# A change to a kernel

A Trainium2 kernel in raw Bass. Each change is traced through the code before it is run; then its result is given, and at the end why.

## The inputs

From the reference program:

~~~python
kernel_name = 'mk_perceiver_d1_seqx_r8_e1b402'
~~~

The reference program's inputs, by name, type and shape:

~~~text
x: float32 [4, 128, 128]
ctx_1024: float32 [4, 2048, 128]
fside_BxSxS2_0: float32 [4, 128, 2048]
mask_Bx1x1xS2_ff0: float32 [4, 1, 1, 2048]
L0_xattn_Wq: float32 [4, 128, 16, 64]
L0_xattn_Wk: float32 [4, 128, 16, 64]
L0_xattn_Wv: float32 [4, 128, 16, 64]
L0_xattn_Wo: float32 [4, 16, 64, 128]
L0_xattn_Wth: float32 [4, 1, 32]
L0_xattn_bth: float32 [4, 32]
L0_xattn_Wto: float32 [4, 32, 1]
L0_xattn_bto: float32 [4, 1]
L0_xattn_Wf1: float32 [4, 128, 512]
L0_xattn_bf1: float32 [4, 512]
L0_xattn_Wf2: float32 [4, 512, 128]
L0_xattn_bf2: float32 [4, 128]
L0_attn_Wq: float32 [16, 128, 8]
L0_attn_bq: float32 [16, 8]
L0_attn_Wk: float32 [16, 128, 8]
L0_attn_bk: float32 [16, 8]
L0_attn_Wv: float32 [16, 128, 8]
L0_attn_bv: float32 [16, 8]
L0_attn_Wo: float32 [128, 128]
L0_attn_bo: float32 [128]
L0_ffn_gate_w: float32 [8, 128]
L0_ffn_w1: float32 [8, 128, 512]
L0_ffn_b1: float32 [8, 512]
L0_ffn_w2: float32 [8, 512, 128]
L0_ffn_b2: float32 [8, 128]
~~~

## The kernel

This version passes the check below. Parts that the changes do not touch are left out, as marked.

~~~python
import math
from contextlib import ExitStack
import concourse.bass as bass
from concourse import mybir
F32 = mybir.dt.float32
F16 = mybir.dt.float16
ALU = mybir.AluOpType
ACT = mybir.ActivationFunctionType
AX = mybir.AxisListType
B, F, D = 4, 128, 128
T = 2048
L, NH, HD = 4, 16, 64
# ... lines 13 to 21 stand in the diff
Q_UP = 64.0
LN_EPS = 1e-5
NE = 8
SH, SK = 16, 8
NEG = -1.0e9
HIGH = 3.0e38
PROB_UP = 14 * math.log(2.0)
FIRST, MID, LAST = 0, 1, 2
SMALL = {
    FIRST: {0: "v", 2: "v", 4: "v", 5: "a", 7: "a", 8: "v", 9: "a", 11: "a", 12: "v", 13: "a", 15: "a"},
    MID: {0: "v", 1: "v", 2: "v", 3: "v", 4: "v", 5: "a", 6: "v", 7: "a", 8: "v", 9: "a", 10: "a",
          11: "a", 12: "v", 13: "a", 14: "v", 15: "a"},
    LAST: {0: "v", 1: "v", 3: "v", 5: "a", 6: "v", 7: "a", 9: "a", 10: "a", 11: "a", 13: "a", 14: "v",
           15: "a", 17: "v", 19: "v", 20: "v", 21: "a", 22: "v"},
}
QUERY_SLOTS = (4, 8, 12, 0)
LAST_SLOTS = 23
def small_count(kind, s, slot, who="av"):
    def n(k, upto=99):
        return sum(1 for j, w in SMALL[k].items() if w in who and j <= upto)
    if kind == FIRST:
        return n(FIRST, slot)
    if kind == MID:
        return (s - 1) * n(MID) + (n(FIRST) + n(MID, slot))
    return n(FIRST) + (STEPS - 2) * n(MID) + n(LAST, slot)
def by_engine(kind, s, slot):
    own = [j for j in SMALL[kind] if j < slot]
    if own:
        j = max(own)
        return SMALL[kind][j], small_count(kind, s, j, SMALL[kind][j])
    if kind == FIRST:
        return None, 0
    w = SMALL[MID][15]
    return w, small_count(kind, s, -1, w)
def perceiver(nc, a, out):
# ... lines 57 to 59 left out
    parts_dram = nc.dram_tensor("ctx_parts", (B, 128, 2, NB, 128), F16, kind="Internal").ap()
# ... lines 61 to 64 left out
    with ExitStack() as top:
        def sem(name):
            return top.enter_context(nc.semaphore(name))
        def sbuf(ctx, name, shape, dtype=F32):
            return ctx.enter_context(nc.sbuf_tensor(name, shape, dtype))
        def psum(ctx, name, shape):
            return ctx.enter_context(nc.psum_tensor(name, shape, F32))
        x_all = sbuf(top, "x_all", [128, B, D])
        ident = sbuf(top, "ident", [128, 128])
        ones = sbuf(top, "ones", [128, 128])
        half = sbuf(top, "half", [128, 3])
# ... lines 76 to 79 left out
        with ExitStack() as mem:
            cross_attention(nc, a, top, mem, sem, sbuf, psum, locals())
        with ExitStack() as mem:
            self_attention_and_experts(nc, a, out, top, mem, sem, sbuf, psum, locals())
def cross_attention(nc, a, top, mem, sem, sbuf, psum, g_):
    x_all, ident, ones, half = g_["x_all"], g_["ident"], g_["ones"], g_["half"]
    stats, moments, dev, rdev = g_["stats"], g_["moments"], g_["dev"], g_["rdev"]
    score_dram, value_dram, x_dram = g_["score_dram"], g_["value_dram"], g_["x_dram"]
    ctx_dram, side_dram, mask_dram = g_["ctx_dram"], g_["side_dram"], g_["mask_dram"]
    parts_dram = g_["parts_dram"]
    ctx_t = sbuf(mem, "ctx_t", [128, 2, B * T], F16)
    side = sbuf(mem, "side", [128, 2 * T])
    ctx_h = sbuf(mem, "ctx_h", [128, 2, 2, NB, 128], F16)
    q_t = sbuf(mem, "q_t", [128, 2, NH, 128], F16)
# ... lines 94 to 100 stand in the diff
    x_t = sbuf(mem, "x_t", [128, 128])
    x_n = sbuf(mem, "x_n", [128, 128])
    mask_loaded, mask_ready = sem("mask_loaded"), sem("mask_ready")
    consts, parts_out = sem("consts"), sem("parts_out")
    prologue(nc, a, mem, sem, sbuf, psum, {**g_, **locals()})
    probs = sbuf(mem, "probs", [128, 2, T])
    part = sbuf(mem, "part", [128, 2, 2, T], F16)
    probs_t = sbuf(mem, "probs_t", [128, 2, 2, NB, 2, 128], F16)
    mix_t = sbuf(mem, "mix_t", [128, 256])
    y_acc = sbuf(mem, "y_acc", [128, 2, 128])
    y_part = sbuf(mem, "y_part", [128, 2, 2, 128])
    x_mid = sbuf(mem, "x_mid", [128, 128])
    f_n = sbuf(mem, "f_n", [128, 128])
    f_t = sbuf(mem, "f_t", [128, 128])
    hid_t = sbuf(mem, "hid_t", [128, FILT])
    wf1 = sbuf(mem, "wf1", [128, FILT])
    wf2 = sbuf(mem, "wf2", [128, FC, 128])
    bf2 = sbuf(mem, "bf2", [1, 128])
    tops = sbuf(mem, "tops", [128, 2])
    negmax = sbuf(mem, "negmax", [128, 2])
    sums = sbuf(mem, "sums", [128, NH])
    rsum = sbuf(mem, "rsum", [128, NH])
    mom = sbuf(mem, "mom", [128, 2, 2])
    st = sbuf(mem, "st", [128, 2, 6])
# ... lines 125 to 143 stand in the diff
    mixing = sem("mixing")
    mix_out = sem("mix_out")
    small = sem("small")
    small_out_a, small_out_v = sem("small_out_a"), sem("small_out_v")
    upper_ready = sem("upper_ready")
    rsum_ready, y_added, base_ready = sem("rsum_ready"), sem("y_added"), sem("base_ready")
    xn_ready = sem("xn_ready")
    fn_ready = sem("fn_ready")
    mom_ready = sem("query_moments"), sem("ffn_moments")
    sd_ready = sem("query_sd"), sem("ffn_sd")
    dve_step = sem("dve_step")
    w_score_in, w_value_in = sem("w_score_in"), sem("w_value_in")
    ctx_next, ffn_in = sem("ctx_next"), sem("ffn_in")
    def at(s, per, off):
        return s * per + off
# ... lines 159 to 176 stand in the diff
            if kind != FIRST and (s - 1) % B == 0:
                lay = (s - 1) // B
                sp.wait_ge(small, small_count(kind, s, -1))
                sp.dma_start(wf1[:, :], a["L0_xattn_Wf1"][lay]).then_inc(ffn_in, 16)
                sp.dma_start(wf2[:, :, :], a["L0_xattn_Wf2"][lay].rearrange("(c p) d -> p c d", p=128)).then_inc(ffn_in, 16)
                sp.dma_start(bf2[:, :], a["L0_xattn_bf2"][lay:lay + 1, :]).then_inc(ffn_in, 16)
            if kind == MID and (s + 1) % B == 0:
                sp.wait_ge(small, small_count(kind, s, 0))
                sp.dma_start(w_score[:, :, :], score_dram[(s + 1) // B]).then_inc(w_score_in, 16)
            if s + 2 < STEPS:
                if kind != FIRST:
                    sp.wait_ge(unit_ready, at(s, UNITS, 0))
                sp.dma_start(side[:, par * T:(par + 1) * T], side_dram[(s + 2) % B]).then_inc(side_next, 16)
# ... lines 190 to 196 stand in the diff
                    sp.wait_ge(small, small_count(kind, s, 3))
# ... lines 198 to 225 stand in the diff
        def base(s):
            pool.wait_ge(y_added, at(s, 5, 5))
# ... lines 228 to 257 stand in the diff
                root(1, s + 1)
        steps(body)
    @block.tensor
    def _(pe):
        def take_small(kind, s, slot):
# ... lines 263 to 323 stand in the diff
                pe.wait_ge(w_score_in, 16 * ((s + 1) // B))
            if j == 4:
                pe.wait_ge(small_out_v, small_count(kind, s, 2, "v"))
            for i in range(4):
                mm = pe.matmul(ps_m[:, i * 128:(i + 1) * 128], w_score[:, 4 * group + i, :], x_t[:, :],
                               start=True, stop=True)
            mm.then_inc(small, 1)
        def small_product(kind, s, j):
            if j not in SMALL[kind]:
                return
            take_small(kind, s, j)
            if j % 2 == 1 and j < 20:
                project(kind, s, j)
            elif j == 0:
                queries(kind, s, j, 3)
            elif j in (4, 8, 12):
                queries(kind, s, j, j // 4 - 1)
            elif j == 2:
                pe.wait_ge(xn_ready, at(s, 1, 1))
                pe.transpose(ps_m[:, 0:128], x_n[:, :], ident[:, :]).then_inc(small, 1)
            elif j in (6, 20):
                pe.wait_ge(fn_ready, s + (j == 20))
                pe.transpose(ps_m[:, 0:128], f_n[:, :], ident[:, :]).then_inc(small, 1)
            elif j in (10, 21):
                pe.wait_ge(ffn_in, 48 * ((s - 1 + (j == 21)) // B + 1))
                pe.wait_ge(small_out_v, small_count(kind, s, 6 if j == 10 else 20, "v"))
                for c in range(FC):
                    mm = pe.matmul(ps_m[:, c * 128:(c + 1) * 128], wf1[:, c * 128:(c + 1) * 128], f_t[:, :],
                                   start=True, stop=True)
                mm.then_inc(small, 1)
            elif j in (14, 22):
                pe.wait_ge(small_out_a, small_count(kind, s, 10 if j == 14 else 21, "a"))
                for c in range(FC):
                    pe.matmul(ps_m[:, 0:128], hid_t[:, c * 128:(c + 1) * 128], wf2[:, c, :], start=c == 0, stop=False)
                pe.matmul(ps_m[:, 0:128], ones[0:1, :], bf2[0:1, :], start=False, stop=True).then_inc(small, 1)
# ... lines 359 to 390 stand in the diff
            elif p >= 3:
                act.wait_ge(y_added, at(s, 5, p - 2))
            dst = y_part[:, p % 2, :, :] if p else y_acc[:, :, :]
# ... lines 394 to 434 stand in the diff
        done = [0]
        def chain(ins):
            ins.then_inc(dve_step, 1)
            done[0] += 1
        def settle():
            dve.wait_ge(dve_step, done[0])
        def normalise(w, src, dst, ready):
            chain(dve.tensor_scalar(rs[:, w:w + 1], sd[:, w:w + 1], NORM_EPS, None, ALU.add))
            settle()
            chain(dve.reciprocal(rs[:, w:w + 1], rs[:, w:w + 1]))
            settle()
            dve.tensor_scalar(dst[:, :], src, mom[:, w, 0:1], rs[:, w:w + 1],
                              ALU.subtract, ALU.mult).then_inc(ready, 1)
        def moments_of(w, rows):
            chain(dve.bn_stats(st[:, w, :], rows))
            settle()
# ... lines 451 to 460 stand in the diff
            if kind == FIRST and m == 0:
# ... lines 462 to 469 stand in the diff
            if i == 0:
                dve.wait_ge(small, small_count(kind, s, j))
                if p == 6:
                    dve.wait_ge(base_ready, at(s, 2, 0) if j < NH else at(s, 2, 2))
                else:
                    dve.wait_ge(small_out_v, small_count(kind, s, j - 2, "v"))
                dve.wait_ge(rsum_ready, at(s, 4, (j - 5) // 4 + 1))
            else:
                settle()
            ins = dve.scalar_tensor_tensor(out=x_mid[:, :], in0=ps_m[:, i * 128:(i + 1) * 128],
                                           scalar=rsum[:, 2 * p + i:2 * p + i + 1],
                                           in1=x_mid[:, :], op0=ALU.mult, op1=ALU.add)
            if i == 0:
# ... lines 483 to 515 stand in the diff
                    moments_of(0, x_all[:, (s + 2) % B, :])
                if kind == FIRST and j == 1:
                    dve.wait_ge(sd_ready[0], 1)
                    normalise(0, x_all[:, 1, :], x_n, xn_ready)
                if j == 13 and s + 1 < STEPS - 1:
                    dve.wait_ge(sd_ready[0], s + 2)
                    normalise(0, x_all[:, (s + 2) % B, :], x_n, xn_ready)
# ... lines 523 to 553 stand in the diff
    stats, moments, dev, rdev = v["stats"], v["moments"], v["dev"], v["rdev"]
    ctx_t, side, ctx_h, q_t, w_score, w_value = (v[n] for n in ("ctx_t", "side", "ctx_h", "q_t", "w_score", "w_value"))
    bias, mask, gw_all = v["bias"], v["mask"], v["gw_all"]
    x_t, x_n, bf1_t = v["x_t"], v["x_n"], v["bf1_t"]
    mask_loaded, mask_ready = v["mask_loaded"], v["mask_ready"]
# ... lines 559 to 561 left out
    with ExitStack() as tmp:
        raw = sbuf(tmp, "raw", [128, 2, 4 * NH * HD])
        ctx_n = sbuf(tmp, "ctx_n", [128, NB, 128])
        bias_sum = sbuf(tmp, "bias_sum", [128, T])
        first_unit = sbuf(tmp, "first_unit", [128, 2, T])
        w_t = sbuf(tmp, "w_t", [128, 3, NH // 2, 128])
        bf1_rows = sbuf(tmp, "bf1_rows", [L * FC, 128])
        ps = psum(tmp, "ps_pro", [128, 8, 512])
# ... lines 570 to 595 left out
        def _(sp):
            def store(i):
                for w, dst in enumerate((score_dram, value_dram)):
                    for c in range(4):
                        emptied(sp, where[("merge", i, w, c)])
                    sp.dma_start(dst[L - 1 - i], (w_score, w_value)[w][:, :, :]).then_inc(merged_out[w], 16)
            gw = gw_all[:, :].rearrange("p (l n) -> p l n", l=L)
            for n, name in enumerate(("Wth", "bth", "Wto")):
                src = a["L0_xattn_" + name]
                if name == "Wth":
                    src = src.rearrange("l i k -> l (i k)")
                elif name == "Wto":
                    src = src.rearrange("l k i -> l (k i)")
                sp.dma_start(gw[:, :, n * K:(n + 1) * K], src.unsqueeze(0).to_broadcast([128, L, K])).then_inc(gw_in, 16)
            for l in range(L):
                sp.dma_start(gw[:, l, 3 * K:3 * K + 1], a["L0_xattn_bto"][l:l + 1, :].to_broadcast([128, 1])).then_inc(gw_in, 16)
            sp.dma_start(side[:, 0:T], v["side_dram"][0]).then_inc(side_in[0], 16)
            sp.dma_start(x_all[:, :, :], v["x_dram"]).then_inc(x_in, 16)
            sp.dma_start(mask[:, :], v["mask_dram"][0:1, :].to_broadcast([128, T])).then_inc(mask_loaded, 16)
            sp.dma_start(bf1_rows[:, :], a["L0_xattn_bf1"].rearrange("l (c p) -> (l c) p", p=128)).then_inc(bf1_in, 16)
            for i in range(L):
# ... lines 617 to 623 left out
                if i >= 1:
                    sp.wait_ge(filled, where[("turn_c", i - 1, 0, 3)] + 1)
                    sp.wait_ge(lower_ctx, i)
                    sp.dma_start(parts_dram[B - i], ctx_h[:, 0, :, :, :]).then_inc(parts_out, 16)
                sp.dma_start(ctx_n[:, :, :], v["ctx_dram"][B - 1 - i]).then_inc(ctx_in, 16)
                if i == 1:
                    sp.wait_ge(mask_used, 1)
                    sp.dma_start(mask[:, :], v["mask_dram"][1:2, :].to_broadcast([128, T])).then_inc(mask_loaded, 16)
                    sp.dma_start(side[:, T:2 * T], v["side_dram"][1]).then_inc(side_in[1], 16)
# ... lines 633 to 635 left out
            sp.dma_start(parts_dram[0], ctx_h[:, 0, :, :, :]).then_inc(parts_out, 16)
# ... lines 637 to 641 left out
        def _(pool):
            pool.memset(ident[:, :], 0.0).then_inc(consts, 1)
            pool.memset(ones[:, :], 1.0).then_inc(consts, 1)
            pool.memset(half[:, 0:1], 0.5).then_inc(consts, 1)
            pool.memset(half[:, 1:2], -0.5).then_inc(consts, 1)
            pool.memset(half[:, 2:3], Q_UP).then_inc(consts, 1)
# ... lines 648 to 651 left out
            def add_bto(n):
                pool.wait_ge(mask_loaded, 16 * (n + 1))
                pool.tensor_scalar(mask[:, :], mask[:, :], gw_all[:, 3 * K:3 * K + 1], Q_UP,
                                   ALU.add, ALU.mult).then_inc(mask_ready, 1)
            def split_ctx(i):
# ... lines 657 to 659 left out
                pool.tensor_copy(ctx_h[:, 0, 0, :, :], ctx_n[:, :, :]).then_inc(upper_ctx, 1)
# ... lines 661 to 673 left out
        def _(pe):
            pe.wait_ge(consts, 6)
            for n, (what, i, w, c) in enumerate(fills):
# ... lines 677 to 679 left out
                if what == "turn_w":
                    if (w, c) == (0, 0):
                        pe.wait_ge(raw_in[i % 2], 64 * (i // 2 + 1))
                    for k in range(4):
                        lo = w * 1024 + (4 * c + k) * 128
# ... lines 685 to 690 left out
                elif what == "merge":
# ... lines 692 to 694 left out
                    odd, part = c // 2, c % 2
                    rows_ = slice(64 * odd, 64 * odd + 64)
                    for k in range(4):
                        pair = 4 * part + k
# ... lines 699 to 719 left out
        def empty(eng, n, vector):
# ... lines 721 to 724 left out
            if what == "turn_w":
# ... lines 726 to 729 left out
                dst, src = w_t[:, w, 4 * c:4 * c + 4, :], bank.rearrange("p (k f) -> p k f", k=4)
            elif what == "turn_c":
                lo = (B - 1 - i) * T + c * 512
                dst, src = ctx_t[:, int(vector), lo:lo + 512], bank
                upper = ctx_t[:, 0, lo:lo + 512]
            elif what == "merge":
                if i >= 1:
                    eng.wait_ge(merged_out[w], 16 * i)
                odd, part = c // 2, c % 2
                dst = (w_score, w_value)[w][:, :, :].rearrange("p (m two) d -> p m two d", two=2)[:, 4 * part:4 * part + 4, odd, :]
                src = bank.rearrange("p (k f) -> p k f", k=4)
            elif what == "turn_b":
                dst, src = bf1_t[:, :], bank[:, 0:L * FC]
            elif what == "turn_x":
                dst, src = x_t[:, :], bank[:, 0:128]
            else:
                dst, src = q_t[:, int(vector), 4 * c:4 * c + 4, :], bank.rearrange("p (k f) -> p k f", k=4)
# ... lines 747 to 761 left out
        def _(act):
# ... lines 763 to 765 left out
            for k in range(K):
                if k >= 2:
                    act.wait_ge(first_added, k - 1)
                act.activation(first_unit[:, k % 2, :], side[:, 0:T], ACT.Relu, scale=gw_all[:, k:k + 1],
                               bias=gw_all[:, K + k:K + k + 1]).then_inc(first_unit_ready, 1)
# ... lines 771 to 774 left out
        def _(dve):
            n_own = [0]
            def own(ins):
# ... lines 778 to 820 left out
def self_attention_and_experts(nc, a, out, top, mem, sem, sbuf, psum, v):
    x_all, ident, ones, half = v["x_all"], v["ident"], v["ones"], v["half"]
# ... lines 823 to 843 left out
    index = sbuf(mem, "index", [128, B, NE])
# ... lines 845 to 1080 left out
        def normalise(ready):
            for b in range(B):
                dve.tensor_scalar(xn[:, b, :], x_all[:, b, :], moments[:, b, 0:1], rdev[:, b:b + 1],
                                  ALU.subtract, ALU.mult).then_inc(ready, 1)
# ... lines 1085 to 1213 left out
~~~

## The check

Each version is built for the chip and then run in the instruction-level simulator with its race detector on. The run must end, and the outputs must be finite and agree with the reference within bounds. A version can fail by a data race, a semaphore race, a deadlock, NaN or inf, wrong values, a read of memory that it has not written, or a refusal by the build. The simulator fills memory that was never written with NaN and refuses most reads of bytes that still belong to an earlier tile.

## Change 1, to the kernel above

~~~diff
--- before.py
+++ after.py
@@ -13,9 +13,12 @@
 K = 32
 FILT = 512
 NB = T // 128
-UNITS = 2 * K
-BY_TENSOR = tuple(4 * j for j in range(NH) if j % 4)
-NDIAG = len(BY_TENSOR) // 2
+UNITS = K
+PAIRS = NH // 2
+BY_TENSOR = tuple(2 * j + 1 for j in range(NH - 1))
+QUARTERS = len(BY_TENSOR)
+REST = T - 512
+MIX_LAG = 7
 FC = FILT // 128
 STEPS = L * B
 NORM_EPS = 1e-6
@@ -94,7 +97,7 @@
     w_score = sbuf(mem, "w_score", [128, NH, 128])
     w_value = sbuf(mem, "w_value", [128, NH, 128])
     bias = sbuf(mem, "bias", [128, 2, T])
-    unit = sbuf(mem, "unit", [128, 4, T // 2])
+    unit = sbuf(mem, "unit", [128, 2, T])
     mask = sbuf(mem, "mask", [128, T])
     gw_all = sbuf(mem, "gw_all", [128, L * 4 * K])
     bf1_t = sbuf(mem, "bf1_t", [128, L * FC])
@@ -125,19 +128,19 @@
     sd = sbuf(mem, "sd", [128, 2])
     rs = sbuf(mem, "rs", [128, 2])
     pace = sbuf(mem, "pace", [128, 4])
-    diag = sbuf(mem, "diag", [128, NDIAG, 128])
-    ps_s = psum(mem, "ps_s", [128, T])
-    ps_g = psum(mem, "ps_g", [128, T // 2])
+    diag = sbuf(mem, "diag", [128, QUARTERS, 128])
+    ps_s = psum(mem, "ps_s", [128, T // 2])
+    ps_g = psum(mem, "ps_g", [128, T])
     ps_u = psum(mem, "ps_u", [128, 512])
     ps_m = psum(mem, "ps_m", [128, 512])
     unit_ready, bias_added = sem("unit_ready"), sem("bias_added")
-    diag_ready, opened = sem("diag_ready"), sem("opened")
+    diag_ready, opened, quarter_added = sem("diag_ready"), sem("opened"), sem("quarter_added")
     scored = sem("scored")
     taken = sem("taken")
     max_ready = sem("max_ready")
     exp_ready = sem("exp_ready")
     upper_part = sem("upper_part")
-    lower_part = sem("lower_part")
+    lower_first, lower_part = sem("lower_first"), sem("lower_part")
     upper_turned = sem("upper_turned_even"), sem("upper_turned_odd")
     lower_turned = sem("lower_turned_even"), sem("lower_turned_odd")
     side_next = sem("side_next")
@@ -159,18 +162,31 @@
     def gw(s, col):
         lo = s // B * 4 * K + col
         return gw_all[:, lo:lo + 1]
+    def kind_of(s):
+        return FIRST if s == 0 else LAST if s == STEPS - 1 else MID
     def steps(body):
         for s in range(STEPS):
-            body(FIRST if s == 0 else LAST if s == STEPS - 1 else MID, s, s % 2)
+            body(kind_of(s), s, s % 2)
     def slots(kind):
         return range(LAST_SLOTS if kind == LAST else NH)
+    def leaving(kind, s, j):
+        out = []
+        if j <= NH and (j or kind != FIRST):
+            out.append((kind, s, j - 1) if j else (kind_of(s - 1), s - 1, NH - 1))
+        if j > NH:
+            out.append((kind, s, j))
+        return [(k2, s2, j2) for k2, s2, j2 in out if j2 in SMALL[k2]]
     block = mem.enter_context(nc.Block())
     @block.sync
     def _(sp):
         def turn(kind, s, j, lower):
-            if not lower and (kind != FIRST or j >= 4):
-                sp.wait_ge(mixing, at(s, NH, j // 2 * 2 - 2))
-            sp.wait_ge(lower_part if lower else upper_part, at(s, NH, j + 1))
+            if lower:
+                sp.wait_ge(lower_first, at(s, NH, j + 1))
+                sp.wait_ge(lower_part, at(s, NH, j + 1))
+            else:
+                if kind != FIRST or j >= 4:
+                    sp.wait_ge(mixing, at(s, PAIRS, j // 2 - 1))
+                sp.wait_ge(upper_part, at(s, NH, j + 1))
             sp.dma_start_transpose(probs_t[:, (j // 2) % 2, lower, :, j % 2, :], part[:, j % 2, lower, :]).then_inc(
                 (lower_turned if lower else upper_turned)[j % 2], 16)
         def body(kind, s, par):
@@ -190,7 +206,7 @@
             for j in range(NH):
                 turn(kind, s, j, 0)
                 if j == 8 and s + 2 < STEPS:
-                    sp.wait_ge(bias_added, at(s, UNITS, K + 1))
+                    sp.wait_ge(bias_added, at(s, UNITS, 1))
                     b2 = (s + 2) % B
                     sp.dma_start(mask[:, :], mask_dram[b2:b2 + 1, :].to_broadcast([128, T])).then_inc(mask_loaded, 16)
                 if j == 3 and kind != FIRST and s % B == 0:
@@ -198,28 +214,30 @@
                     sp.dma_start(w_value[:, :, :], value_dram[s // B]).then_inc(w_value_in, 16)
                 if j == 5 and kind != LAST:
                     if kind != FIRST:
-                        sp.wait_ge(mixing, at(s, NH, 0))
+                        sp.wait_ge(mixing, at(s, PAIRS, 0))
                     sp.dma_start(ctx_h[:, 1 - par, :, :, :], parts_dram[(s + 1) % B]).then_inc(ctx_next, 16)
                 turn(kind, s, j, 1)
         steps(body)
     @block.gpsimd
     def _(pool):
-        def parts_of(kind, s, j):
+        def upper_of(kind, s, j):
             if kind != FIRST or j >= 2:
                 pool.wait_ge(upper_turned[j % 2], at(s, 8 * NH, 16 * (j // 2)))
             pool.wait_ge(exp_ready, at(s, NH, j + 1))
             pool.tensor_copy(part[:, j % 2, 0, :], probs[:, j % 2, :]).then_inc(upper_part, 1)
+        def lower_of(kind, s, j):
             pool.wait_ge(upper_part, at(s, NH, j + 1))
             if kind != FIRST or j >= 2:
                 pool.wait_ge(lower_turned[j % 2], at(s, 8 * NH, 16 * (j // 2)))
-            pool.tensor_tensor(part[:, j % 2, 1, :], probs[:, j % 2, :], part[:, j % 2, 0, :],
-                               ALU.subtract).then_inc(lower_part, 1)
+            for lo, done in ((0, lower_first), (T // 2, lower_part)):
+                hi = lo + T // 2
+                pool.tensor_tensor(part[:, j % 2, 1, lo:hi], probs[:, j % 2, lo:hi], part[:, j % 2, 0, lo:hi],
+                                   ALU.subtract).then_inc(done, 1)
         def root(w, n):
             pool.wait_ge(mom_ready[w], n)
             pool.tensor_tensor(sd[:, w:w + 1], mom[:, w, 1:2], half[:, 0:1], ALU.pow).then_inc(sd_ready[w], 1)
         def add_pair(s, p):
-            kind = FIRST if s == 0 else LAST if s == STEPS - 1 else MID
-            pool.wait_ge(small_out_a, small_count(kind, s, 5 + 2 * p, "a"))
+            pool.wait_ge(small_out_a, small_count(kind_of(s), s, 5 + 2 * p, "a"))
             if s or p > 1:
                 pool.wait_ge(y_added, at(s, 5, p - 1))
             pool.tensor_tensor(y_acc[:, :, :], y_acc[:, :, :], y_part[:, p % 2, :, :], ALU.add).then_inc(y_added, 1)
@@ -228,30 +246,32 @@
             pool.tensor_tensor(x_mid[:, :], y_acc[:, 0, :], y_acc[:, 1, :], ALU.add).then_inc(base_ready, 1)
             pool.wait_ge(base_ready, at(s, 2, 1))
             pool.tensor_tensor(x_mid[:, :], x_mid[:, :], x_all[:, s % B, :], ALU.add).then_inc(base_ready, 1)
+        def diagonal(s, n):
+            pool.tensor_tensor(diag[:, n, :], ident[:, :], gw(s + 1, 2 * K + BY_TENSOR[n]).to_broadcast([128, 128]),
+                               ALU.mult).then_inc(diag_ready, 1)
         def body(kind, s, par):
+            if kind == FIRST:
+                for n in range(QUARTERS):
+                    diagonal(0, n)
+                root(0, 1)
             for j in range(NH):
-                if j == 0 and kind == FIRST:
-                    root(0, 1)
                 if j == 11 and s + 1 < STEPS - 1:
                     root(0, s + 2)
                 if j == 0 and kind != FIRST:
                     add_pair(s - 1, 5)
                     base(s - 1)
-                if j == 0 and kind != LAST and (kind == FIRST or (s + 1) % B == 0):
-                    if kind != FIRST:
-                        pool.wait_ge(bias_added, at(s, UNITS, 0))
-                    for n in range(NDIAG):
-                        ins = pool.tensor_tensor(diag[:, n, :], ident[:, :],
-                                                 gw(s + 1, 2 * K + BY_TENSOR[n]).to_broadcast([128, 128]), ALU.mult)
-                    ins.then_inc(diag_ready, 1)
+                if kind == MID and s + 2 < STEPS and (s + 2) % B == 0 and j >= 1:
+                    pool.wait_ge(quarter_added, at(s, QUARTERS, j))
+                    diagonal(s + 1, j - 1)
                 if j in (8, 10, 12, 14):
                     add_pair(s, (j - 6) // 2)
-                parts_of(kind, s, j)
+                upper_of(kind, s, j)
+                if j == 4 and kind != FIRST:
+                    root(1, s)
+                lower_of(kind, s, j)
                 if j == 10 and s + 2 < STEPS:
                     pool.wait_ge(mask_loaded, at(s, 16, 48))
                     pool.tensor_scalar(mask[:, :], mask[:, :], gw(s + 2, 3 * K), Q_UP, ALU.add, ALU.mult).then_inc(mask_ready, 1)
-                if j == 3 and kind != FIRST:
-                    root(1, s)
             if kind == LAST:
                 add_pair(s, 5)
                 base(s)
@@ -263,61 +283,64 @@
             who, n = by_engine(kind, s, slot)
             if who is not None:
                 pe.wait_ge(small_out_a if who == "a" else small_out_v, n)
-        def scores(kind, s, j):
-            if j == 12:
+        def scores(kind, s, j, h):
+            if h == 0 and j == 12:
                 pe.wait_ge(small_out_v, small_count(kind, s, 0, "v"))
-            elif j % 4 == 0 and kind != FIRST:
-                pe.wait_ge(small_out_v, small_count(FIRST if s == 1 else MID, s - 1, j + 4, "v"))
+            elif h == 0 and j % 4 == 0 and kind != FIRST:
+                pe.wait_ge(small_out_v, small_count(kind_of(s - 1), s - 1, j + 4, "v"))
             bcol = (s % B) * T
-            for h in range(2):
-                if not (kind == FIRST and j == 0):
-                    pe.wait_ge(taken, at(s, 2 * NH, 2 * j - 1 + h))
-                for q_part, c_part, c in ((0, 0, 0), (0, 1, 0), (0, 0, 1), (0, 1, 1), (1, 0, 0), (1, 0, 1)):
-                    lo = (2 * h + c) * 512
-                    mm = pe.matmul(ps_s[:, lo:lo + 512], q_t[:, q_part, j, :],
-                                   ctx_t[:, c_part, bcol + lo:bcol + lo + 512],
-                                   start=(q_part, c_part) == (0, 0), stop=q_part == 1)
-                mm.then_inc(scored, 1)
-        def mix(kind, s, step, j, i):
-            lower = j % 2 == 1
-            head = j - 3 if lower else j - 4
-            par = (head // 2) % 2
-            own = step if head >= 0 else 1 - step
-            if i == 0:
-                if lower:
-                    for odd in range(2):
-                        pe.wait_ge(upper_turned[odd], at(s, 8 * NH, 16 * (head // 2 + 1)))
-                        pe.wait_ge(lower_turned[odd], at(s, 8 * NH, 16 * (head // 2 + 1)))
-                    if kind != FIRST or head >= 2:
-                        pe.wait_ge(mix_out, at(s, NH // 2, head // 2))
-                    if kind != FIRST and j == 3:
-                        pe.wait_ge(ctx_next, at(s, 16, 0))
-            for k in (2 * i, 2 * i + 1):
-                k += 0 if lower else NB // 2
+            if kind == LAST and h == 1:
+                pe.wait_ge(bias_added, at(s, UNITS, 0))
+                dst = ps_g
+            else:
+                dst = ps_s
+            if kind == LAST and j:
+                pe.wait_ge(taken, at(s, 2 * NH, 2 * j - 1 + h))
+            elif not (kind == FIRST and j == 0 and h == 0) and not (kind == LAST and h):
+                pe.wait_ge(taken, at(s, 2 * NH, 2 * j + h))
+            for q_part, c_part, c in ((0, 0, 0), (0, 1, 0), (0, 0, 1), (0, 1, 1), (1, 0, 0), (1, 0, 1)):
+                lo = (2 * h + c) * 512
+                mm = pe.matmul(dst[:, c * 512:(c + 1) * 512], q_t[:, q_part, j, :],
+                               ctx_t[:, c_part, bcol + lo:bcol + lo + 512],
+                               start=(q_part, c_part) == (0, 0), stop=q_part == 1)
+            mm.then_inc(scored, 1)
+        def mix(kind, s, t):
+            n, q = (32 * s + t - MIX_LAG) // 4, (32 * s + t - MIX_LAG) % 4
+            if n < 0 or n >= PAIRS * STEPS:
+                return
+            of, pair = n // PAIRS, n % PAIRS
+            if q == 0:
+                for odd in range(2):
+                    pe.wait_ge(upper_turned[odd], at(of, 8 * NH, 16 * (pair + 1)))
+                    pe.wait_ge(lower_turned[odd], at(of, 8 * NH, 16 * (pair + 1)))
+                if n >= 2:
+                    pe.wait_ge(mix_out, n - 1)
+                if of and pair == 0:
+                    pe.wait_ge(ctx_next, at(of, 16, 0))
+            out = ps_u[:, n % 2 * 256:(n % 2 + 1) * 256]
+            for k in range(4 * q, 4 * q + 4):
                 for c_part, p_part in ((0, 0), (0, 1), (1, 0)):
-                    mm = pe.matmul(ps_u[:, 0:256], ctx_h[:, own, c_part, k, :],
-                                   probs_t[:, par, p_part, k, :, :].rearrange("p h f -> p (h f)"),
+                    mm = pe.matmul(out, ctx_h[:, of % 2, c_part, k, :],
+                                   probs_t[:, pair % 2, p_part, k, :, :].rearrange("p h f -> p (h f)"),
                                    start=k == 0 and (c_part, p_part) == (0, 0), stop=k == NB - 1 and c_part == 1)
-            if i == 3:
+            if q == 3:
                 mm.then_inc(mixing, 1)
-        def add_unit(kind, s, m):
-            half, k = m // K, m % K
-            if half == 0 and k == BY_TENSOR[0]:
-                pe.wait_ge(diag_ready, (s + 1) // B + 1)
+        def add_quarter(s, j):
+            if s == 0 or (s + 1) % B == 0:
+                pe.wait_ge(diag_ready, QUARTERS * ((s + 1) // B) + j + 1)
+            m = BY_TENSOR[j]
             pe.wait_ge(unit_ready, at(s, UNITS, m + 1))
             pe.wait_ge(bias_added, at(s, UNITS, m))
-            for lo in (0, 512):
-                mm = pe.matmul(ps_g[:, lo:lo + 512], diag[:, BY_TENSOR.index(k), :], unit[:, m % 4, lo:lo + 512],
-                               start=False, stop=True, skip_group_check=True)
-            mm.then_inc(bias_added, 1)
+            pe.matmul(ps_g[:, REST:T], diag[:, j, :], unit[:, m % 2, REST:T],
+                      start=False, stop=True, skip_group_check=True).then_inc(quarter_added, 1)
         def project(kind, s, j):
-            head = j - 5
-            pe.wait_ge(mix_out, at(s, NH // 2, head // 2 + 1))
+            head = (j - 5) % NH
+            pe.wait_ge(mix_out, at(s, PAIRS, (j - 5) // 2 + 1))
             if kind != FIRST and j == 5:
                 pe.wait_ge(w_value_in, 16 * (s // B))
             for i in range(2):
                 mm = pe.matmul(ps_m[:, i * 128:(i + 1) * 128], mix_t[:, i * 128:(i + 1) * 128],
-                               w_value[:, (head + i) % NH, :], start=True, stop=True)
+                               w_value[:, head + i, :], start=True, stop=True)
             mm.then_inc(small, 1)
         def queries(kind, s, j, group):
             if kind == MID and j == 4:
@@ -359,32 +382,35 @@
         def body(kind, s, par):
             for j in slots(kind):
                 if j < NH:
-                    scores(kind, s, j)
-                    if kind != LAST and 4 * j in BY_TENSOR:
-                        add_unit(kind, s, 4 * j)
-                for i in range(4):
-                    if (kind != FIRST or j >= 3) and j <= NH + 2:
-                        mix(kind, s, par, j, i)
-                    if i == 1:
-                        small_product(kind, s, j)
-        for lo in (0, 512):
-            mm = pe.matmul(ps_g[:, lo:lo + 512], ident[:, :], w_value[:, 0:4, :].rearrange("p n d -> p (n d)"),
-                           start=True, stop=True)
-        mm.then_inc(opened, 1)
+                    scores(kind, s, j, 1)
+                mix(kind, s, 2 * j)
+                if kind != LAST and j < QUARTERS:
+                    add_quarter(s, j)
+                if j < NH - 1:
+                    scores(kind, s, j + 1, 0)
+                elif j == NH - 1 and kind != LAST:
+                    scores(kind_of(s + 1), s + 1, 0, 0)
+                if kind == LAST or j < NH:
+                    mix(kind, s, 2 * j + 1)
+                small_product(kind, s, j)
+        pe.matmul(ps_g[:, REST:T], ident[:, :], w_value[:, 0:4, :].rearrange("p n d -> p (n d)"),
+                  start=True, stop=True).then_inc(opened, 1)
+        scores(FIRST, 0, 0, 0)
         steps(body)
     @block.scalar
     def _(act):
         def unit_of(kind, s, par, m):
-            if kind != FIRST or m >= 4:
-                act.wait_ge(bias_added, at(s, UNITS, m - 3))
-            half, k = (m // K) % 2, m % K
-            lo = (par if m >= UNITS else 1 - par) * T + half * (T // 2)
+            if kind != FIRST or m >= 2:
+                act.wait_ge(bias_added, at(s, UNITS, m - 1))
+            if 3 <= m < UNITS and m - 2 in BY_TENSOR:
+                act.wait_ge(quarter_added, at(s, QUARTERS, BY_TENSOR.index(m - 2) + 1))
+            lo = (par if m >= UNITS else 1 - par) * T
             to = s + 2 if m >= UNITS else s + 1
-            act.activation(unit[:, m % 4, :], side[:, lo:lo + T // 2], ACT.Relu,
+            k = m % UNITS
+            act.activation(unit[:, m % 2, :], side[:, lo:lo + T], ACT.Relu,
                            scale=gw(to, k), bias=gw(to, K + k)).then_inc(unit_ready, 1)
         def scaled_pair(kind, s, j):
             p = (j - 5) // 2
-            act.wait_ge(small, small_count(kind, s, j))
             act.wait_ge(rsum_ready, at(s, 4, p // 2 + 1))
             if p == 0 and kind != FIRST:
                 act.wait_ge(base_ready, at(s, 2, 0))
@@ -394,41 +420,42 @@
             for i in range(2):
                 ins = act.activation(dst[:, i, :], ps_m[:, i * 128:(i + 1) * 128], ACT.Copy, scale=rsum[:, 2 * p + i:2 * p + i + 1])
             ins.then_inc(small_out_a, 1)
+        def take(kind, s, j):
+            act.wait_ge(small, small_count(kind, s, j))
+            if j in QUERY_SLOTS:
+                group = QUERY_SLOTS.index(j)
+                act.activation(q_t[:, 0, 4 * group:4 * group + 4, :],
+                               ps_m[:, :].rearrange("p (n f) -> p n f", n=4), ACT.Copy).then_inc(upper_ready, 1)
+            elif j in (10, 21):
+                lo = (s - 1 + (j == 21)) // B * FC
+                for c in range(FC):
+                    ins = act.activation(hid_t[:, c * 128:(c + 1) * 128], ps_m[:, c * 128:(c + 1) * 128],
+                                         ACT.Relu, bias=bf1_t[:, lo + c:lo + c + 1])
+                ins.then_inc(small_out_a, 1)
+            else:
+                scaled_pair(kind, s, j)
         def body(kind, s, par):
+            more = kind != LAST
             if kind == FIRST:
-                for m in range(2):
-                    unit_of(kind, s, par, m)
+                unit_of(kind, s, par, 0)
             for j in slots(kind):
-                more = kind != LAST
                 if more:
-                    for m in (4 * j + 2, 4 * j + 3):
-                        unit_of(kind, s, par, m)
+                    unit_of(kind, s, par, 2 * j + 1)
+                for kind2, s2, j2 in leaving(kind, s, j):
+                    if j2 in QUERY_SLOTS or SMALL[kind2][j2] == "a":
+                        take(kind2, s2, j2)
+                if more and (j < NH - 1 or s + 2 < STEPS):
+                    if j == NH - 1:
+                        act.wait_ge(side_next, at(s, 16, 16))
+                    unit_of(kind, s, par, 2 * j + 2)
+                if j % 2 == 1 and (kind != FIRST or j >= 5) and j <= NH + 3:
+                    act.wait_ge(mixing, at(s, PAIRS, (j - 5) // 2 + 1))
+                    act.activation(mix_t[:, :], ps_u[:, (j - 5) // 2 % 2 * 256:((j - 5) // 2 % 2 + 1) * 256],
+                                   ACT.Copy).then_inc(mix_out, 1)
                 if j < NH:
                     act.wait_ge(max_ready, at(s, NH, j + 1))
                     act.activation(probs[:, j % 2, :], probs[:, j % 2, :], ACT.Exp, scale=-1.0,
                                    bias=negmax[:, j % 2:j % 2 + 1], accum_out=sums[:, j:j + 1]).then_inc(exp_ready, 1)
-                if j in SMALL[kind] and j in QUERY_SLOTS:
-                    act.wait_ge(small, small_count(kind, s, j))
-                    group = QUERY_SLOTS.index(j)
-                    act.activation(q_t[:, 0, 4 * group:4 * group + 4, :],
-                                   ps_m[:, :].rearrange("p (n f) -> p n f", n=4), ACT.Copy).then_inc(upper_ready, 1)
-                elif SMALL[kind].get(j) == "a" and j in (10, 21):
-                    act.wait_ge(small, small_count(kind, s, j))
-                    lo = (s - 1 + (j == 21)) // B * FC
-                    for c in range(FC):
-                        ins = act.activation(hid_t[:, c * 128:(c + 1) * 128], ps_m[:, c * 128:(c + 1) * 128],
-                                             ACT.Relu, bias=bf1_t[:, lo + c:lo + c + 1])
-                    ins.then_inc(small_out_a, 1)
-                if more and (j < NH - 1 or s + 2 < STEPS):
-                    if j == NH - 1:
-                        act.wait_ge(side_next, at(s, 16, 16))
-                    for m in (4 * j + 4, 4 * j + 5):
-                        unit_of(kind, s, par, m)
-                if SMALL[kind].get(j) == "a" and j % 2 == 1 and j < NH:
-                    scaled_pair(kind, s, j)
-                if j % 2 == 0 and (kind != FIRST or j >= 4) and j <= NH + 2:
-                    act.wait_ge(mixing, at(s, NH, j - 2))
-                    act.activation(mix_t[:, :], ps_u[:, 0:256], ACT.Copy).then_inc(mix_out, 1)
         steps(body)
     @block.vector
     def _(dve):
@@ -451,10 +478,7 @@
             dve.memset(pace[:, 2 + w:3 + w], 0.0)
             dve.bn_aggr(mom[:, w, :], st[:, w, :]).then_inc(mom_ready[w], 1)
         def add_unit(kind, s, par, m):
-            half, k = m // K, m % K
-            if k in BY_TENSOR:
-                return
-            lo, hi = half * (T // 2), (half + 1) * (T // 2)
+            hi = REST if m in BY_TENSOR else T
             dve.wait_ge(unit_ready, at(s, UNITS, m + 1))
             if kind != FIRST or m:
                 dve.wait_ge(bias_added, at(s, UNITS, m))
@@ -462,8 +486,10 @@
                 dve.wait_ge(opened, 1)
             if m == 0:
                 dve.wait_ge(mask_ready, at(s, 1, 2))
-            dve.scalar_tensor_tensor(out=bias[:, 1 - par, lo:hi] if k == K - 1 else ps_g[:, :], in0=unit[:, m % 4, :],
-                                     scalar=gw(s + 1, 2 * K + k), in1=mask[:, lo:hi] if k == 0 else ps_g[:, :],
+            if m and m - 1 in BY_TENSOR:
+                dve.wait_ge(quarter_added, at(s, QUARTERS, BY_TENSOR.index(m - 1) + 1))
+            dve.scalar_tensor_tensor(out=bias[:, 1 - par, :] if m == K - 1 else ps_g[:, 0:hi], in0=unit[:, m % 2, 0:hi],
+                                     scalar=gw(s + 1, 2 * K + m), in1=mask[:, :] if m == 0 else ps_g[:, 0:hi],
                                      op0=ALU.mult, op1=ALU.add).then_inc(bias_added, 1)
         def add_head(kind, s, j, i):
             p = (j - 5) // 2 % 8
@@ -483,33 +509,53 @@
                 chain(ins)
             else:
                 ins.then_inc(small_out_v, 1)
+        def negative_maximum(s, par, j, h, lo):
+            if h == 0 and (s or j >= 2):
+                dve.wait_ge(lower_first, at(s, NH, j - 1))
+            elif s or j >= 2:
+                dve.wait_ge(lower_part, at(s, NH, j - 1))
+            dve.wait_ge(scored, at(s, 2 * NH, 2 * j + 1 + h))
+            if h == 0 and (s or j):
+                dve.wait_ge(max_ready, at(s, NH, j))
+            if h == 0 and j == 0 and s:
+                dve.wait_ge(bias_added, at(s, UNITS, 0))
+            src = ps_g if kind_of(s) == LAST and h else ps_s
+            dve.memset(pace[:, h:h + 1], 0.0)
+            dve.tensor_tensor_reduce(probs[:, j % 2, lo:lo + T // 2], src[:, 0:T // 2], bias[:, par, lo:lo + T // 2],
+                                     -1.0 / Q_UP, HIGH, ALU.add, ALU.min, tops[:, h:h + 1]).then_inc(taken, 1)
+        def take(kind, s, j):
+            if j in (2, 6, 20):
+                dve.wait_ge(small, small_count(kind, s, j))
+                dve.tensor_copy((x_t if j == 2 else f_t)[:, :], ps_m[:, 0:128]).then_inc(small_out_v, 1)
+            elif j in (14, 22):
+                dve.wait_ge(small, small_count(kind, s, j))
+                dve.tensor_tensor(x_all[:, (s + (3 if j == 14 else 0)) % B, :],
+                                  ps_m[:, 0:128], x_mid[:, :], ALU.add).then_inc(small_out_v, 1)
+            elif j in QUERY_SLOTS:
+                group = QUERY_SLOTS.index(j)
+                heads = slice(4 * group, 4 * group + 4)
+                dve.wait_ge(upper_ready, at(s, 4, 1 + sorted(QUERY_SLOTS).index(j)))
+                dve.tensor_tensor(q_t[:, 1, heads, :], ps_m[:, :].rearrange("p (n f) -> p n f", n=4),
+                                  q_t[:, 0, heads, :], ALU.subtract).then_inc(small_out_v, 1)
+            else:
+                add_head(kind, s, j, 0)
+                add_head(kind, s, j, 1)
+                if j in (3, 19):
+                    dve.wait_ge(small_out_v, small_count(kind, s, j, "v"))
+                    moments_of(1, x_mid[:, :])
         def body(kind, s, par):
+            more = kind != LAST
             for j in slots(kind):
-                pair = j in SMALL[kind] and j % 2 == 1 and j < 20
-                adds_heads = pair and SMALL[kind][j] == "v"
-                if pair and j % 4 == 1:
-                    p = (j - 5) // 2 % 8
-                    dve.wait_ge(exp_ready, at(s, NH, j - 1))
-                    dve.reciprocal(rsum[:, 2 * p:2 * p + 4], sums[:, 2 * p:2 * p + 4]).then_inc(rsum_ready, 1)
                 if j < NH:
-                    for h in range(2):
-                        if h == 0 and not (kind == FIRST and j < 2):
-                            dve.wait_ge(lower_part, at(s, NH, j - 1))
-                        dve.wait_ge(scored, at(s, 2 * NH, 2 * j + 1 + h))
-                        if h == 0 and not (kind == FIRST and j == 0):
-                            dve.wait_ge(max_ready, at(s, NH, j))
-                        if h == 0 and j == 0 and kind != FIRST:
-                            dve.wait_ge(bias_added, at(s, UNITS, 0))
-                        dve.memset(pace[:, h:h + 1], 0.0)
-                        lo, hi = h * (T // 2), (h + 1) * (T // 2)
-                        dve.tensor_tensor_reduce(probs[:, j % 2, lo:hi], ps_s[:, lo:hi], bias[:, par, lo:hi], -1.0 / Q_UP, HIGH,
-                                                 ALU.add, ALU.min, tops[:, h:h + 1]).then_inc(taken, 1)
+                    negative_maximum(s, par, j, 0, 0)
+                    if more:
+                        add_unit(kind, s, par, 2 * j)
+                    negative_maximum(s, par, j, 1, T // 2)
                     dve.wait_ge(taken, at(s, 2 * NH, 2 * j + 2))
                     dve.tensor_scalar(negmax[:, j % 2:j % 2 + 1], tops[:, 0:1], tops[:, 1:2], PROB_UP,
                                       ALU.min, ALU.add).then_inc(max_ready, 1)
-                if kind != LAST:
-                    add_unit(kind, s, par, 4 * j)
-                    add_unit(kind, s, par, 4 * j + 1)
+                if more:
+                    add_unit(kind, s, par, 2 * j + 1)
                 if kind == FIRST and j == 0:
                     moments_of(0, x_all[:, 1, :])
                 if j == 9 and s + 1 < STEPS - 1:
@@ -523,31 +569,16 @@
                 if kind != FIRST and j == 5:
                     dve.wait_ge(sd_ready[1], s)
                     normalise(1, x_mid[:, :], f_n, fn_ready)
-                if SMALL[kind].get(j) == "v" and j in (2, 6, 20):
-                    dve.wait_ge(small, small_count(kind, s, j))
-                    dve.tensor_copy((x_t if j == 2 else f_t)[:, :], ps_m[:, 0:128]).then_inc(small_out_v, 1)
-                if kind != LAST:
-                    add_unit(kind, s, par, 4 * j + 2)
-                    add_unit(kind, s, par, 4 * j + 3)
-                if SMALL[kind].get(j) == "v" and j in (14, 22):
-                    dve.wait_ge(small, small_count(kind, s, j))
-                    dve.tensor_tensor(x_all[:, (s + (3 if j == 14 else 0)) % B, :],
-                                      ps_m[:, 0:128], x_mid[:, :], ALU.add).then_inc(small_out_v, 1)
-                if adds_heads:
-                    add_head(kind, s, j, 0)
-                    add_head(kind, s, j, 1)
-                if j in (3, 19) and adds_heads:
-                    dve.wait_ge(small_out_v, small_count(kind, s, j, "v"))
-                    moments_of(1, x_mid[:, :])
-                    if j == 19:
-                        dve.wait_ge(sd_ready[1], s + 1)
-                        normalise(1, x_mid[:, :], f_n, fn_ready)
-                if SMALL[kind].get(j) == "v" and j in QUERY_SLOTS:
-                    group = QUERY_SLOTS.index(j)
-                    heads = slice(4 * group, 4 * group + 4)
-                    dve.wait_ge(upper_ready, at(s, 4, 1 + sorted(QUERY_SLOTS).index(j)))
-                    dve.tensor_tensor(q_t[:, 1, heads, :], ps_m[:, :].rearrange("p (n f) -> p n f", n=4),
-                                      q_t[:, 0, heads, :], ALU.subtract).then_inc(small_out_v, 1)
+                if j % 4 == 1 and j in SMALL[kind] and j < 20:
+                    p = (j - 5) // 2 % 8
+                    dve.wait_ge(exp_ready, at(s, NH, j - 1))
+                    dve.reciprocal(rsum[:, 2 * p:2 * p + 4], sums[:, 2 * p:2 * p + 4]).then_inc(rsum_ready, 1)
+                for kind2, s2, j2 in leaving(kind, s, j):
+                    if SMALL[kind2][j2] == "v":
+                        take(kind2, s2, j2)
+                if j == 19:
+                    dve.wait_ge(sd_ready[1], s + 1)
+                    normalise(1, x_mid[:, :], f_n, fn_ready)
         steps(body)
 def prologue(nc, a, mem, sem, sbuf, psum, v):
     x_all, ident, ones, half = v["x_all"], v["ident"], v["ones"], v["half"]
~~~

### Trace

1. Hunks in order.
 - Constants: UNITS 64→32, BY_TENSOR = 1,3,…,29, QUARTERS 15, REST 1536, MIX_LAG 7.
 - Buffers: `unit` becomes [128,2,T] (same bytes). `diag` grows from 6 to 15 blocks. `ps_s` shrinks to 1024 columns and `ps_g` grows to 2048. New semaphores `quarter_added`, `lower_first`.
 - `leaving` names the slot whose small product is drained. SP `turn` and `bias_added` counts change.
 - Pool: `upper_of`/`lower_of` split, `diagonal` per block, `root` moved.
 - PE: `scores` by half with new `taken` counts, `mix` in quarters alternating halves of `ps_u`, `add_quarter`, `project`, new order in `body`.
 - ACT: full-width units, `take`, mix copy alternating halves of `ps_u`.
 - DVE: `add_unit` to REST or T, `negative_maximum`, `take`, new order.

2. PSUM space: `ps_s` 2 banks, `ps_g` 4, `ps_u` 1, `ps_m` 1, total 8. This fits exactly. `diag` adds 9·512 = 4608 bytes per partition. The total cannot be formed from the printed lines because some allocations are left out.

3. Can PE and DVE meet in `ps_g`? For m = 1, DVE uses `ps_g[:, 0:hi]` with hi = 1536, banks 0 to 2, while PE writes `ps_g[:, REST:T]`, bank 3. PE first waits `bias_added` ≥ 32s+1, so unit 0, which wrote all four banks, has ended. Unit 2 waits `quarter_added` ≥ 15s+1 before touching bank 3. The last quarter is m = 29, j = 14; unit 30 waits 15s+15. Unit 31 is not in BY_TENSOR and follows unit 30 through `bias_added`. The opening matmul and `opened` precede the first use. No unordered use of a shared bank here.

4. Is `unit` overwritten early? Unit m takes buffer m%2. ACT waits `bias_added` for m-1 entries, covering DVE's read of unit m-2; for m = 3…31 with m-2 odd it also waits `quarter_added`. At m = 31, index 14 gives 15s+15. At the next step's m = 1 the previous occupant is 31, read by DVE alone, and `bias_added` ≥ 32s covers it. Closed by `if 3 <= m < UNITS and m - 2 in BY_TENSOR`.

5. Are scores overwritten before they are taken? Head j half 0 waits 32s+2j, so both halves of head j-1 are gone. Half 1 waits 32s+2j+1, so this head's half 0 is gone from the same two banks. In LAST, half 1 uses `ps_g` columns 0:1024: j = 0 waits `bias_added` 32·15, and later heads wait 2j-1+h, the same half of the previous head. DVE selects the same source. Values agree.

6. Deadlock at slot j? DVE takes half 0, then unit 2j, which needs quarter j-1 from the previous PE slot. PE issues half 1 after `taken` 2j+1, then the mix, then quarter j, which needs unit 2j+1 from ACT (made at slot start) and `bias_added` 2j+1. DVE then takes half 1; PE's next score half waits `taken` 2j+2. ACT's unit 2j+2 waits only for unit 2j to be added. At j = 15 the same pattern opens the next step's score. No cycle appears.

7. Diagonals: FIRST builds 15; at s = 2 (next at 6, 10) block j-1 waits `quarter_added` 30+j, the last read of that block. At s = 3 PE waits 15·1+j+1. The replacement is ordered after the read and before the next one.

8. `mix` timing. Pair n occupies ticks 4n+7 to 4n+10; ticks 2j and 2j+1 belong to slot j. Pair 0 runs at ticks 7, 8, 9, 10: slots 3, 4, 4, 5. Pair 1 starts at tick 11, the second tick of slot 5. Later pairs repeat this, since 32 ticks a step equals eight pairs of four. The last pair, 127, ends at tick 515 = 480+35, LAST slot 17, which `slots(LAST)` reaches.

9. Is `mix_t` overwritten before `project` reads it? The copy of pair 1 waits `mixing` 2, raised in slot 7; `project` of pair 0 is in slot 5 on PE. The Trainium skill (TensorE page) states that matmuls complete in program order, so the increment follows the projection. Closed.

10. Can PE write `ps_u` while ACT reads it? PE writes `out = ps_u[:, n % 2 * 256:(n % 2 + 1) * 256]`; ACT copies the other half. `ps_u` is [128, 512] fp32, 2048 bytes: one bank. Both halves cover all four quadrants of that same bank.

11. What orders pair 1 against the copy of pair 0? In slot 5 PE finishes pair 0 (tick 10, `mixing` = 1), then `add_quarter`, `scores(6, 0)`, then tick 11 starts pair 1. Its waits are the `upper_turned`/`lower_turned` counts and `if n >= 2: pe.wait_ge(mix_out, n - 1)`. For n = 1 there is no `mix_out` wait. For n = 2 the wait is 1, which covers only pair 0, not pair 1. In general the copy of pair n-1 raises `mix_out` to n, one more than PE demands.

12. Could an indirect wait close it? ACT's slot 5 issues unit 11, drains slot 4, issues unit 12, then waits `mixing` 1 and copies, then runs exp 5. PE between ticks 10 and 11 waits `unit_ready` 12 (unit 11, before the copy), `bias_added` 11, and `taken` 12, which is DVE's head 5 maximum. That DVE path needs `scored`, unit 10 and Pool's head 3, none of them after the ACT copy. The transposes concern heads 2 and 3, whose exps are earlier on ACT. `project(5)`, which waits `mix_out` 1, comes after tick 11 in PE order. At a middle pair, n = 20, the same gap stands in slot 11 of step 2.

13. Do the times even keep them apart? The copy follows unit 12, 2048 elements on ACT, itself started after `bias_added` 11; PE waits about one DVE half-maximum and six matmuls. These lie close together, and no semaphore separates them. The Trainium skill (PSUM page) says two engines on one bank and quadrant collide even at disjoint columns, and to guard by bank. The removed wait `mix_out` at `head // 2` had demanded every earlier copy.

14. Remaining places: pairs' `probs_t` reuse waits `mixing` at pair-1, the right count. `ctx_h[:, 1 - par]` is refilled after `mixing` 8s. Halves of `lower_first` and `lower_part` match DVE's halves. `pace` and `tops` reuse follows `max_ready`.

15. Forecast: counts, values and progress appear sound. The fault met first is the PE write into one half of the `ps_u` bank while ACT may still read the other half, from pair 1 onwards. A checker that treats PSUM bank conflicts as races should report it; a checker that compares only bytes would let it through.

Verdict before the run: it fails with a data race (chance of passing: 31 in 100).

### Result

The version failed with a data race.

~~~text
PsumBankConflict: PSUM bank conflict (core 0): PE WRITE(ps_u) and the earlier Activation READ(ps_u) both use PSUM bank 6, partitions 0-31, and nothing orders them: the earlier instruction is Activation instruction #118 and engine PE is only synchronized with Activation instructions through #115.
Prior Instruction I-17411 : ACT Activation wait:S[mixing]>=1 out=[dt.float32@mix_t_set:[[256, 128], [1, 256]]] in=[dt.float32@ps_u_set:[[512, 128], [1, 256]], 0, 1, 0] func=ActivationFunctionType.Copy  update:S[mix_out]++1
Current Instruction I-5180 :  PE Matmult wait:S[lower_turned_odd]>=32 out=[dt.float32@ps_u_set+256:[[512, 128], [1, 256]]] in=[dt.float16@probs_t_set+8192:[[16384, 128], [1, 256]], dt.float16@ctx_h_set:[[8192, 128], [1, 128]]] start_tensor_calc=True stop_tensor_calc=False tile_size=(128, 128) tile_position=(0, 0) 
~~~

## Trying a fix

Step 11 found this fault. ACT's copy, which waits `mixing` 1, reads columns 0:256 of `ps_u`; PE's matmul into `ps_u+256` is pair 1's first, with no `mix_out` wait. Both use bank 6. Every pair n from 1 must wait for n copies.

~~~diff
--- before.py
+++ after.py
@@ -314,6 +314,6 @@
                     pe.wait_ge(upper_turned[odd], at(of, 8 * NH, 16 * (pair + 1)))
                     pe.wait_ge(lower_turned[odd], at(of, 8 * NH, 16 * (pair + 1)))
-                if n >= 2:
-                    pe.wait_ge(mix_out, n - 1)
+                if n >= 1:
+                    pe.wait_ge(mix_out, n)
                 if of and pair == 0:
                     pe.wait_ge(ctx_next, at(of, 16, 0))
~~~

Pair n now starts after the copy of pair n-1, so PE and ACT alternate on the bank. The new risk is deadlock: PE waits in slot 2n+3 for ACT's copy of that slot, which needs `mixing` n from the slot's first tick, unit 2j+2 and drains already issued, none behind the wait. Pair 127 waits for 127, raised in LAST slot 17. A second fault hidden behind the first remains possible. Chance of passing: 80 in 100.

The patched version passed the check.

The run confirms the added wait and the forecast that it brings no deadlock; the patched version was not run on a chip. It cures the fault: each pair waits for the copy before it, on the one bank, and no more order is added than that. It gives up the overlap of a copy with the next pair's matmuls, so the alternating halves, which stay, no longer buy one. No second fault showed, and no other printed place needs the same mend.

## Why change 1 failed

The order needed is per PSUM bank and 32-partition quadrant, not per byte: the message names bank 6 and partitions 0-31, and the Trainium skill's PSUM page gives the same rule. Before the change, `mix` waited for `mix_out` at `at(s, NH // 2, head // 2)`, every earlier copy, so reusing columns 0:256 was safe.

By that page the fault could also show on a chip: TensorE writing while ScalarE reads one bank and quadrant raises `PSUM_COLLISION`, even at disjoint columns, and colliding reads return wrong data. Whether the two would overlap there was not tried.

The trace in hindsight. The forecast of the trace was right, and by the right cause. Steps 10 to 12 decided it. Step 8 is false where it says the last pair "ends at tick 515 = 480+35, LAST slot 17": pair 127 starts there and ends at tick 518 = 480+38, slot 19, still inside `slots(LAST)`. Step 6 is also too narrow where it says that ACT's unit 2j+2 "waits only for unit 2j to be added": at j = 15 ACT waits for `side_next` as well. The result settles step 15's doubt: between two engines in PSUM the checker works by bank and 32-partition quadrant, so disjoint bytes of one such bank and quadrant do not pass when nothing orders the two. Step 2's unformed space total is settled too, since the program was built and simulated.

To carry over. When a change double-buffers a PSUM tile by column halves and relaxes the reuse wait by one, check whether both halves share a bank, and if they do whether any wait still orders the TensorE write after the other engine's read.
